# A change to a kernel

A Trainium2 kernel in Tile. Each change is traced through the code before it is run; then its result is given, and at the end why.

## The inputs

From the reference program:

~~~python
kernel_name = 'mk_perceiver_d1_seqx_r2_412ca3'
~~~

The reference program's inputs, by name, type and shape:

~~~text
x: float32 [16, 64, 512]
ctx_1024: float32 [16, 512, 512]
mask_BxS2_bf1: bool [16, 512]
L0_xattn_g_x: float32 [512]
L0_xattn_b_x: float32 [512]
L0_xattn_g_l: float32 [512]
L0_xattn_b_l: float32 [512]
L0_xattn_w_q: float32 [512, 512]
L0_xattn_w_kv: float32 [512, 1024]
L0_xattn_w_out: float32 [512, 512]
L0_xattn_g_o: float32 [512]
L0_xattn_b_o: float32 [512]
L0_attn_Wq: float32 [512, 512]
L0_attn_Wk: float32 [512, 512]
L0_attn_Wv: float32 [512, 512]
L0_attn_Wo: float32 [512, 512]
L0_attn_lambda_q1: float32 [32]
L0_attn_lambda_k1: float32 [32]
L0_attn_lambda_q2: float32 [32]
L0_attn_lambda_k2: float32 [32]
L0_attn_ln_w: float32 [64]
L0_attn_ln_b: float32 [64]
L0_ffn_w_gate: float32 [1408, 512]
L0_ffn_w_up: float32 [1408, 512]
L0_ffn_w_down: float32 [512, 1408]
~~~

## The kernel

This version passes the check below. Parts that the changes do not touch are left out, as marked.

~~~python
# ... lines 1 to 5 stand in the diff
from concourse.masks import make_identity
from concourse._compat import with_exitstack
F32 = mybir.dt.float32
F32R = mybir.dt.float32r
U32 = mybir.dt.uint32
U8 = mybir.dt.uint8
AF = mybir.ActivationFunctionType
ALU = mybir.AluOpType
AX = mybir.AxisListType
PSUM = bass.MemoryType.PSUM
DRAM = bass.MemoryType.DRAM
P = 128
D = 512
KC = D // P
B = 16
S = 64
N = 512
NJ = N // P
NT = B * S // P
FF = 1408
NF = FF // P
BLK = 16
CHUNKS = [(at, min(D, FF - at)) for at in range(0, FF, D)]
MASKED = 3.0e38
BIG = 3.4e38
# ... lines 31 to 36 stand in the diff
def f32(t):
    return t.bitcast(F32)
class Common:
    def __init__(self, ctx, tc):
        nc = tc.nc
        self.tc, self.nc = tc, nc
        const = ctx.enter_context(tc.tile_pool(name="const", bufs=1))
        self.const = const
        self.ident = const.tile([P, P], F32, tag="ident", name="ident")
        make_identity(nc, self.ident)
        self.mhalf = const.tile([P, 8], F32, tag="mhalf", name="mhalf")
# ... lines 48 to 53 stand in the diff
        self.slots = ctx.enter_context(tc.tile_pool(name="slots", bufs=1))
        self.ps_mm = ctx.enter_context(tc.tile_pool(name="ps_mm", bufs=3, space=PSUM))
        self.ps_tr = ctx.enter_context(tc.tile_pool(name="ps_tr", bufs=2, space=PSUM))
        self.ps_sim = ctx.enter_context(tc.tile_pool(name="ps_sim", bufs=1, space=PSUM))
        self.ps_av = ctx.enter_context(tc.tile_pool(name="ps_av", bufs=1, space=PSUM))
    def slot(self, n, name, dt=F32R, shape=(P, KC, D)):
        return self.slots.tile(list(shape), dt, tag=f"s{n}", name=name)
    def mm(self, name):
        return self.ps_mm.tile([P, D], F32, tag="mm", name=name)
    def tr(self, name):
        return self.ps_tr.tile([P, D], F32, tag="tr", name=name)
    def product(self, ps, parts, ks, start=True, stop=True):
        terms = [(0, 2), (0, 3), (1, 2)]
        n, last = 0, len(terms) * len(ks) - 1
        for i, j in terms:
            for k in ks:
                p = parts(k)
                self.nc.tensor.matmul(
                    ps, lhsT=p[i], rhs=p[j], start=start and n == 0, stop=stop and n == last
                )
                n += 1
    def split(self, hi, lo, src, by=None):
        self.nc.scalar.copy(hi, src)
        (by or self.nc.vector).tensor_tensor(lo, src, f32(hi), ALU.subtract)
    def halves(self, raw, hi, lo, src, by=None):
        self.nc.sync.dma_start(raw, src.rearrange("(k p) n -> p k n", p=P))
        for k in range(KC):
            self.split(hi[:, k, :], lo[:, k, :], raw[:, k, :], by)
        return hi, lo
    def rstd(self, var, n, eps, scale, name):
        nc = self.nc
        r = self.small.tile([P, n], F32, tag=f"rstd{n}", name=f"rstd_{name}")
        nc.gpsimd.tensor_scalar(r, var, scale, eps, ALU.mult, ALU.add)
        nc.gpsimd.tensor_tensor(r, r, self.mhalf[:, :n], ALU.pow)
        return r
    def moments(self, src, name, out=None):
        nc = self.nc
        st = self.small.tile([P, 6], F32, tag="st", name=f"st_{name}")
        mv = out if out is not None else self.small.tile([P, 2], F32, tag="mv", name=f"mv_{name}")
        nc.vector.bn_stats(st, src)
        nc.vector.bn_aggr(mv, st)
        r = mv[:, 1:2]
        nc.gpsimd.tensor_scalar(r, r, 1.0, LN_EPS, ALU.mult, ALU.add)
        self.last = nc.gpsimd.tensor_tensor(r, r, self.mhalf[:, :1], ALU.pow).ins
# ... lines 98 to 112 stand in the diff
        def spread(t):
            return t.unsqueeze(2).to_broadcast([P, nb, BLK])
        m = self.small.tile([P, nb], F32, tag="q_m", name=f"qm_{name}")
        s = self.small.tile([P, nb], F32, tag="q_s", name=f"qs_{name}")
        e = pool.tile([P, n], F32, tag=tag, name=f"qe_{name}")
        nc.vector.tensor_reduce(m, blocks(w), AX.X, ALU.max, apply_absolute_value=True)
# ... lines 119 to 132 stand in the diff
    def __init__(self, ctx, tc):
        pool = ctx.enter_context(tc.tile_pool(name="scratch", bufs=1, space=DRAM))
        def dram(name, shape):
            return pool.tile(shape, F32, tag=name, name=name)
        self.q = [dram(f"q_d{g}", [P, GB, KC, 2, S]) for g in range(B // GB)]
        self.k = [dram(f"k_d{g}", [P, GB, KC, 2, S]) for g in range(B // GB)]
        self.v = [dram(f"v_d{p}", [P, D]) for p in range(NT)]
        self.mr = [dram(f"mr_d{b}", [1, 2 * N]) for b in range(B)]
        self.gu = {
            (w, c): dram(f"{w}_d{c}", [P, 2, KC, n])
            for w in ("g", "u")
            for c, (_, n) in enumerate(CHUNKS)
        }
        self.dn = [dram(f"d_d{c}", [P, 2, n // P, D]) for c, (_, n) in enumerate(CHUNKS)]
class Quantise:
    def __init__(self, cm, sc, w1, w2, i):
        self.cm, self.sc, self.w1, self.w2 = cm, sc, w1, w2
        self.jobs = [(w, i["w_gate" if w == "g" else "w_up"], n, None) for n in range(NF) for w in "gu"]
        self.jobs += [("d", i["w_down"], r, c) for c in range(len(CHUNKS)) for r in range(KC)]
        self.jobs.reverse()
        self.ready = []
    def quantise(self, count=1):
        for _ in range(min(count, len(self.jobs))):
            job = which, src, r, c = self.jobs.pop()
# ... lines 157 to 163 stand in the diff
        for _ in range(min(count, len(self.ready))):
            (which, _, r, c), w = self.ready.pop(0)
            nk = KC if c is None else CHUNKS[c][1] // P
            pt = cm.tr(f"qt_{which}_{r}_{c}")
            cm.transpose_chunks(pt, w, nk)
            hl = self.w1.tile([P, 2, KC, P], F32R, tag="q_hl", name=f"qhl_{which}_{r}_{c}")[:, :, :nk, :]
            cm.split(hl[:, 0], hl[:, 1], pt[:, : nk * P].rearrange("p (k n) -> p k n", n=P))
            if which == "d":
                dst = self.sc.dn[c][:, :, :, r * P : (r + 1) * P]
            else:
                cc, off = divmod(r, KC)
                dst = self.sc.gu[which, cc][:, :, :, off * P : (off + 1) * P]
            for h in range(2):
                nc.gpsimd.dma_start(dst[:, h], f32(hl[:, h]))
class Context:
    def __init__(self, cm, sc, i, gx, bx):
        self.cm, self.sc, self.i, self.gx, self.bx = cm, sc, i, gx, bx
        self.nat, self.mv, self.raw, self.mr, self.done = {}, {}, {}, {}, {}
    def load(self, b):
        if b < B:
            self.nat[b] = self.cm.slot(11, f"nat_{b}", F32)
            self.cm.nc.sync.dma_start(self.nat[b], self.i["ctx"][b].rearrange("(p j) d -> p j d", j=NJ))
            self.mv[b] = self.cm.small.tile([P, NJ, 2], F32, tag="cmv", name=f"cmv_{b}")
    def stats(self, b, j):
        if b < B:
            nc = self.cm.nc
            st = self.cm.small.tile([P, 6], F32, tag="st", name=f"cst_{b}_{j}")
            nc.vector.bn_stats(st, self.nat[b][:, j, :])
            nc.vector.bn_aggr(self.mv[b][:, j, :], st)
    def spread(self, b):
        if b >= B:
            return
        cm, nc, mv = self.cm, self.cm.nc, self.mv.pop(b)
        self.nat.pop(b)
        self.raw[b] = cm.slot(10, f"raw_{b}", F32)
        nc.sync.dma_start(self.raw[b], self.i["ctxT"][b].rearrange("(c p) n -> p c n", p=P))
        st = cm.small.tile([P, 2, NJ], F32, tag="mrs", name=f"mrs_{b}")
        nc.gpsimd.tensor_scalar(st[:, 1, :], mv[:, :, 1], 1.0, LN_EPS, ALU.mult, ALU.add)
        nc.gpsimd.tensor_tensor(st[:, 1, :], st[:, 1, :], cm.mhalf[:, :NJ], ALU.pow)
        nc.gpsimd.tensor_copy(st[:, 0, :], mv[:, :, 0])
        with nc.allow_non_contiguous_dma(reason="a few words for each partition"):
            nc.gpsimd.dma_start(self.sc.mr[b].rearrange("o (s p j) -> p (o s) j", s=2, j=NJ), st)
        self.mr[b] = cm.slots.tile([P, 2, N], F32, tag="mr", name=f"mr_{b}")
        nc.sync.dma_start(
            self.mr[b].rearrange("p s t -> p (s t)"), self.sc.mr[b].to_broadcast([P, 2 * N])
        )
    def chunk(self, b, c):
        if b >= B:
            return
        cm, nc = self.cm, self.cm.nc
        if c == 0:
            at = 6 + 2 * (b % 2)
            self.done[b] = cm.slot(at, f"xh_{b}"), cm.slot(at + 1, f"xl_{b}")
        hi, lo = (t[:, c, :] for t in self.done[b])
        t, mr = self.raw[b][:, c, :], self.mr[b]
        g, o = self.gx[:, c : c + 1], self.bx[:, c : c + 1]
        nc.gpsimd.tensor_tensor(t, t, mr[:, 0, :], ALU.subtract)
        nc.vector.scalar_tensor_tensor(t, t, g, mr[:, 1, :], ALU.mult, ALU.mult)
        nc.scalar.activation(hi, t, AF.Identity, bias=o)
        nc.vector.scalar_tensor_tensor(lo, t, o, f32(hi), ALU.add, ALU.subtract)
        if c == KC - 1:
            self.raw.pop(b), self.mr.pop(b)
class CrossWeights:
    def __init__(self, cm, i):
        self.cm, self.i = cm, i
        for name in ("g_l", "b_l", "g_x", "b_x"):
            t = cm.const.tile([P, KC], F32, tag=name, name=name)
            setattr(self, name.replace("_", ""), t)
    def load(self, *names):
        nc = self.cm.nc
        with nc.allow_non_contiguous_dma(reason="a vector onto partitions"):
            for name in names:
                t = getattr(self, name.replace("_", ""))
                nc.sync.dma_start(t, self.i[name].rearrange("(c p) -> p c", p=P))
class SelfConstants:
    def __init__(self, cm, i):
        self.cm, self.i = cm, i
        nc, const = cm.nc, cm.const
        self.cos = const.tile([P, HEAD_DIM], F32, tag="cos", name="cos")
        self.sin = const.tile([P, HEAD_DIM], F32, tag="sin", name="sin")
        self.neglam = const.tile([P, 1], F32, tag="neglam", name="neglam")
        self.lnwb = const.tile([P, 2], F32, tag="lnwb", name="lnwb")
    def load(self):
        cm, nc, i = self.cm, self.cm.nc, self.i
        nc.sync.dma_start(self.cos, i["cos"])
        nc.sync.dma_start(self.sin, i["sin"])
        lv = cm.const.tile([P, 4, HEAD_DIM], F32, tag="lv", name="lv")
        for n, name in enumerate(("lq1", "lq2", "lk1", "lk2")):
            nc.sync.dma_start(lv[:, n, :], i[name].partition_broadcast(P))
        nc.vector.tensor_tensor(lv[:, :2, :], lv[:, :2, :], lv[:, 2:, :], ALU.mult)
        dots = cm.const.tile([P, 2], F32, tag="dots", name="dots")
        nc.vector.tensor_reduce(dots, lv[:, :2, :], AX.X, ALU.add)
        nc.scalar.activation(dots, dots, AF.Exp)
        nc.vector.tensor_tensor(self.neglam, dots[:, 1:2], dots[:, 0:1], ALU.subtract)
        nc.vector.tensor_scalar(self.neglam, self.neglam, -LAMBDA_INIT, None, ALU.add)
        with nc.allow_non_contiguous_dma(reason="a vector onto partitions"):
            for n, name in enumerate(("ln_w", "ln_b")):
                for h in range(2):
                    nc.sync.dma_start(
                        self.lnwb[h * S : (h + 1) * S, n : n + 1],
                        i[name].rearrange("(p o) -> p o", o=1),
                    )
        nc.vector.tensor_scalar_mul(self.lnwb, self.lnwb, 1.0 - LAMBDA_INIT)
def latents(tc, cm, sc, i, cw, cx, sa):
    with ExitStack() as ctx:
        _latents(ctx, tc, cm, sc, i, cw, cx, sa)
def _latents(ctx, tc, cm, sc, i, cw, cx, sa):
    nc = tc.nc
    pool = ctx.enter_context(tc.tile_pool(name="l_1", bufs=1, reuse_waits="tile"))
    for p in range(GT):
        nc.sync.dma_start(cm.x[p], i["x"][p * P : (p + 1) * P, :])
    def weight(name, hi, lo, src, by=None):
        for k in range(KC):
            raw = pool.tile([P, D], F32, tag="raw", bufs=6, name=f"raw_{name}_{k}")
            nc.sync.dma_start(raw, src[k * P : (k + 1) * P, :])
            cm.split(hi[:, k, :], lo[:, k, :], raw, by)
        return hi, lo
    wq_h = pool.tile([P, KC, D], F32R, tag="wqh", name="wqh")
    wq_l = pool.tile([P, KC, D], F32R, tag="wql", name="wql")
    w_k = cw.w_k = cm.slot(0, "wkh"), cm.slot(1, "wkl")
# ... lines 284 to 294 stand in the diff
            lns[g] = tuple(
                pool.tile([P, KC, GT * P], F32R, tag=f"ln{h}", bufs=2, name=f"ln{h}_{g}") for h in "hl"
            )
        pt = cm.tr(f"lt_{p}")
        cm.transpose_chunks(pt, zs.pop(p), KC)
# ... lines 300 to 309 stand in the diff
    def by_latent(ps):
        return ps.rearrange("p (b q) -> p b q", q=S)
    def queries(g):
        hi, lo = lns[g]
        st = pool.tile([P, GB, KC, 2, S], F32R, tag="qst", bufs=2, name=f"qst_{g}")
        for m in range(KC):
            cols = slice(m * P, (m + 1) * P)
            ps = cm.mm(f"lq_{g}_{m}")[:, : GT * P]
            cm.product(
                ps, lambda k: (wq_h[:, k, cols], wq_l[:, k, cols], hi[:, k, :], lo[:, k, :]), range(KC)
            )
            src = by_latent(ps)
            nc.scalar.mul(st[:, :, m, 0, :], src, S**-0.5)
            nc.vector.scalar_tensor_tensor(
                st[:, :, m, 1, :], src, S**-0.5, f32(st[:, :, m, 0, :]), ALU.mult, ALU.subtract
            )
        nc.gpsimd.dma_start(sc.q[g], f32(st))
    def keys(g):
        hi, lo = lns[g]
        st = pool.tile([P, GB, KC, 2, S], F32R, tag="kst", bufs=1, name=f"kst_{g}")
        for m in range(KC):
            cols = slice(m * P, (m + 1) * P)
            ps = cm.mm(f"lk_{g}_{m}")[:, : GT * P]
            cm.product(
                ps,
# ... lines 335 to 337 left out
            cm.split(st[:, :, m, 0, :], st[:, :, m, 1, :], by_latent(ps))
        nc.gpsimd.dma_start(sc.k[g], f32(st))
    def values(g):
        hi, lo = lns[g]
        for n in range(GT):
            p = g * GT + n
            rows = slice(n * P, (n + 1) * P)
            ps = cm.mm(f"lv_{p}")
            cm.product(
                ps,
                lambda k: (hi[:, k, rows], lo[:, k, rows], w_v[0][:, k, :], w_v[1][:, k, :]),
                range(KC),
            )
# ... lines 351 to 361 stand in the diff
    for g in range(last + 1):
        nxt = range((g + 1) * GT, min((g + 2) * GT, NT))
        for p in nxt:
            nc.sync.dma_start(cm.x[p], i["x"][p * P : (p + 1) * P, :])
        if g == 0:
            with tc.issue_after(cm.last):
# ... lines 368 to 376 stand in the diff
        values(g)
        if g == 0:
            for j in range(NJ):
                cx.stats(0, j)
            cx.spread(0)
            cx.load(1)
# ... lines 383 to 390 stand in the diff
    cx.spread(1)
    cx.load(2)
def cross_attention(tc, cm, sc, i, cw, cx, w1, w2, att):
    nc = tc.nc
    quant = Quantise(cm, sc, w1, w2, i)
    w_k, w_v, w_o = cw.w_k, cw.w_v, cw.w_o
    masks, qs = [], []
    for e in range(2):
# ... lines 399 to 437 stand in the diff
            ps,
            lambda k: (w_k[0][:, k, cols], w_k[1][:, k, cols], hi[:, k, :], lo[:, k, :]),
            range(KC),
        )
        kT = (w1, w2)[m % 2].tile([P, 2, N + S], F32R, tag=f"kT{m % 2}", name=f"kT_{b}_{m}")
        cm.split(kT[:, 0, ctx_cols], kT[:, 1, ctx_cols], ps)
        nc.vector.tensor_copy(kT[:, :, lat_cols], f32(st["kl"][:, m, :, :]))
        st["k", m] = kT
    def values(b, t):
        hi, lo = cx.done[b]
        cols = slice(t * P, (t + 1) * P)
        ps = cm.mm(f"pv_{b}_{t}")
        cm.product(
            ps,
# ... lines 452 to 454 left out
        v = w1.tile([P, D], F32, tag="v", bufs=4, name=f"v_{b}_{t}")
        nc.scalar.copy(v, ps)
        state[b]["v"].append(v)
    def softmax(b, m):
        st = state[b]
        e = b % 2
        q, kT = qs[e], st.pop(("k", m))
        ps = cm.ps_sim.tile([P, 2, D], F32, tag="sim", name=f"sim_{b}_{m}")
        half = (N + S) // 2
        for h in range(2):
            cols = slice(h * half, (h + 1) * half)
            cm.product(
                ps[:, h, :half],
# ... lines 468 to 511 stand in the diff
            for h in range(2):
                half = slice(h * S, (h + 1) * S)
                at = (2 * m + h) * S
                nc.tensor.matmul(
                    st["av"][half, m, :],
                    lhsT=w[:, half],
                    rhs=v[:, at : at + S],
                    start=(n == 0),
                    stop=(n == len(pairs) - 1),
                )
    def collect(b):
        p, e = divmod(b, 2)
        st = state.pop(b)
        rt = cm.small.tile([P, KC], F32, tag="rt", name=f"rt_{b}")
        nc.vector.reciprocal(rt, st["tot"])
        if e == 0:
            state["o", p] = w1.tile([P, KC, 2, S], F32, tag="o", bufs=2, name=f"o_{p}")
        o = state["o", p]
        for h in range(2):
            rows = slice(h * S, (h + 1) * S)
            nc.vector.tensor_tensor(
                o[e * S : (e + 1) * S, :, h, :],
                st["av"][rows],
                rt[rows].unsqueeze(2).to_broadcast([S, KC, S]),
                ALU.mult,
            )
# ... lines 538 to 544 stand in the diff
        ol = w2.tile([P, KC, P], F32R, tag="ol", name=f"ol_{p}")
        cm.split(oh, ol, pt.rearrange("p (k n) -> p k n", n=P))
        state["oT", p] = oh, ol
    def out_product(p):
        oh, ol = state.pop(("oT", p))
        po = cm.mm(f"po_{p}")
        cm.product(
            po, lambda k: (oh[:, k, :], ol[:, k, :], w_o[0][:, k, :], w_o[1][:, k, :]), range(KC)
        )
        z = w2.tile([P, D], F32, tag="one", name=f"oz_{p}")
        cm.normalize(z, po, f"o_{p}")
        nc.gpsimd.tensor_tensor(z, z, rows_o["g_o"], ALU.mult)
        nc.gpsimd.tensor_tensor(z, z, rows_o["b_o"], ALU.add)
        nc.gpsimd.tensor_tensor(cm.x[p], cm.x[p], z, ALU.add)
        cm.moments(cm.x[p], f"a_{p}", cm.x_mv[:, p, :])
    begin(0)
    for b in range(B):
        done = (b - 2) // 2 if b >= 2 and b % 2 == 0 else None
        for m in range(KC):
            keys(b, m)
            if m >= 1:
                softmax(b, m - 1)
# ... lines 567 to 575 stand in the diff
        begin(b + 1)
        for t in range(NJ):
            values(b, t)
            if t == 0:
                softmax(b, KC - 1)
            if t <= 1:
                turn(b, t + 2)
            if t == 2:
                turn_latents(b)
            cx.stats(b + 2, t)
            if t < (3 if b % 4 == 0 else 2):
                quant.quantise()
        cx.spread(b + 2)
        cx.load(b + 3)
# ... lines 590 to 595 left out
    out_turn(NT - 1)
    att.project(0, "Wk")
    out_product(NT - 1)
class SelfAttention:
    def __init__(self, cm, i, sa, w1, w2):
        self.cm, self.nc, self.i, self.sa, self.w1, self.w2 = cm, cm.nc, i, sa, w1, w2
        self.k_bd, self.w_bd, self.W, self.st = [], [], {}, {}
# ... lines 603 to 605 left out
    def weight(self, name, at):
        cm = self.cm
        raw = cm.slot(10, f"{name}r", F32)
        self.W[name] = cm.halves(
            raw, cm.slot(at, f"{name}h"), cm.slot(at + 1, f"{name}l"), self.i[name], self.nc.gpsimd
        )
    def begin(self):
        cm, w1 = self.cm, self.w1
        self.k_bd.append(self.zeros(cm.slot(11, "k_bd0", F32, (P, 2, KC, 4, S))))
        self.weight("Wq", 6)
        self.weight("Wk", 0)
        for n in range(2):
            tag = ("four1", "kT0")[n]
            self.w_bd.append(self.zeros(w1.tile([P, 8, P], F32, tag=tag, name=f"w_bd{n}")))
        self.norm(0)
        self.norm(1)
        self.turn(0)
        self.weight("Wv", 8)
        self.weight("Wo", 2)
        self.k_bd.append(self.zeros(cm.slot(4, "k_bd1", F32, (P, 2, KC, 4, S))))
    def rope(self, ps, name):
        nc, w1, sa = self.nc, self.w1, self.sa
        G = D // HEAD_DIM
        cos = sa.cos.unsqueeze(1).to_broadcast([P, G, HEAD_DIM])
        sin = sa.sin.rearrange("p (n two) -> p n two", two=2)
        pairs = ps.rearrange("p (g n two) -> p g n two", g=G, two=2)
        c = w1.tile([P, D], F32, tag="prT", bufs=4, name=f"rc_{name}")
        s = w1.tile([P, D], F32, tag="o", bufs=2, name=f"rs_{name}")
        turned = s.rearrange("p (g n two) -> p g n two", g=G, two=2)
# ... lines 635 to 646 left out
    def norm(self, t):
        cm = self.cm
        z = self.w2.tile([P, D], F32, tag="tri", bufs=3, name=f"z_{t}")
        cm.normalize(z, cm.x[t], f"a_{t}", cm.x_mv[:, t, :])
        self.st["z", t] = z
    def turn(self, t):
        cm, w2 = self.cm, self.w2
        pt = cm.tr(f"zt_{t}")
        cm.transpose_chunks(pt, self.st.pop(("z", t)), KC)
        zh = w2.tile([P, KC, P], F32R, tag="two_h", bufs=2, name=f"zh_{t}")
        zl = w2.tile([P, KC, P], F32R, tag="two_l", bufs=2, name=f"zl_{t}")
        cm.split(zh, zl, pt.rearrange("p (k n) -> p k n", n=P))
        self.st["zT", t] = zh, zl
    def project(self, t, name):
        zh, zl = self.st["zT", t]
        ps = self.cm.mm(f"{name}_{t}")
# ... lines 663 to 672 left out
    def turn_qk(self, t):
        cm, nc = self.cm, self.nc
        pt = cm.tr(f"kt_{t}")
        cm.transpose_chunks(pt, self.st.pop(("Wk", t)), KC)
        for s in range(4):
            rows = slice(s * 32, (s + 1) * 32)
            dst = self.k_bd[t % 2][rows, :, :, s, :].rearrange("p e c t -> p c e t")
            nc.scalar.copy(dst, pt[rows].rearrange("p (c e t) -> p c e t", c=KC, e=2))
        pt = cm.tr(f"qt_{t}")
        cm.transpose_chunks(pt, self.st.pop(("Wq", t)), KC)
        qT = self.w1.tile([P, KC, P], F32, tag="q_e", name=f"qT_{t}")
        nc.scalar.copy(qT, pt.rearrange("p (k n) -> p k n", n=P))
        self.st["qT", t] = qT
    def scores(self, t):
        qT = self.st.pop(("qT", t))
        ps = self.cm.ps_sim.tile([P, KC, 4 * S], F32, tag="sim", name=f"sc_{t}")
        for c in range(KC):
            for e in range(2):
                rows = slice(e * S, (e + 1) * S)
# ... lines 692 to 699 left out
    def softmax(self, t):
        nc, small = self.nc, self.cm.small
        sc = self.st.pop(("sc", t))
        def spread(a):
            return a.unsqueeze(2).to_broadcast([P, 16, S])
        mx = small.tile([P, 16], F32, tag="mx", name=f"mx_{t}")
        nc.vector.tensor_reduce(mx, sc, AX.X, ALU.max)
        ex = self.w1.tile([P, 16, S], F32, tag="q_hl", name=f"ex_{t}")
        nc.vector.tensor_tensor(ex, sc, spread(mx), ALU.subtract)
        nc.scalar.activation(ex, ex, AF.Exp, scale=HEAD_DIM**-0.25)
        sm = small.tile([P, 16], F32, tag="sm", name=f"sm_{t}")
        nc.vector.tensor_reduce(sm, ex, AX.X, ALU.add)
        nc.vector.reciprocal(sm, sm)
        second = sm.rearrange("p (h c) -> p h c", c=2)[:, :, 1]
        nc.vector.tensor_scalar_mul(second, second, self.sa.neglam)
        nc.vector.tensor_tensor(ex, ex, spread(sm), ALU.mult)
        both = ex.rearrange("p (h c) t -> p h c t", c=2)
        for e, by in enumerate((nc.vector, nc.gpsimd)):
            rows = slice(e * S, (e + 1) * S)
            by.tensor_tensor(
                self.w_bd[t % 2][rows, :, rows], both[rows, :, 0, :], both[rows, :, 1, :], ALU.add
            )
    def turn_w(self, t):
        cm, nc = self.cm, self.nc
        wb = self.w_bd[t % 2]
        wbT = self.w2.tile([P, 8, P], F32, tag="four0", name=f"wbT_{t}")
        for g in range(2):
            half = slice(4 * g, 4 * g + 4)
            pt = cm.tr(f"wt_{t}_{g}").rearrange("p (h n) -> p h n", n=P)
            for h in range(4):
                nc.tensor.transpose(pt[:, h, :], wb[:, 4 * g + h, :], cm.ident)
            nc.scalar.copy(wbT[:, half, :], pt)
        self.st["wT", t] = wbT
    def weigh(self, t):
        cm, nc = self.cm, self.nc
        v, wbT = self.st.pop(("v", t)), self.st.pop(("wT", t))
# ... lines 736 to 744 left out
        o = self.w1.tile([P, 8, S], F32, tag="oh", name=f"on_{t}")
        nc.scalar.activation(o, po, AF.Square)
        ms = cm.small.tile([P, 8], F32, tag="ms", name=f"ms_{t}")
        nc.vector.tensor_reduce(ms, o, AX.X, ALU.add)
        r = cm.rstd(ms, 8, RMS_EPS, 1.0 / S, f"o_{t}")
        nc.vector.tensor_tensor(o, po, r.unsqueeze(2).to_broadcast([P, 8, S]), ALU.mult)
        self.st["o", t] = o
    def turn_o(self, t):
        cm, nc, sa = self.cm, self.nc, self.sa
        o = self.st.pop(("o", t))
        pt = cm.tr(f"ot_{t}")
        cm.transpose_chunks(pt, o.rearrange("p h d -> p (h d)"), KC)
        oT = self.w2.tile([P, KC, P], F32, tag="ol", name=f"oT_{t}")
        nc.scalar.activation(
            oT,
            pt.rearrange("p (k n) -> p k n", n=P),
            AF.Identity,
# ... lines 762 to 769 stand in the diff
    def out(self, t):
        cm = self.cm
        oh, ol = self.st.pop(("oT", t))
        ps = cm.mm(f"wo_{t}")
        wh, wl = self.W["Wo"]
        cm.product(
            ps, lambda k: (oh[:, k, :], ol[:, k, :], wh[:, k, :], wl[:, k, :]), range(KC)
        )
        self.nc.vector.tensor_tensor(cm.x[t], ps, cm.x[t], ALU.add)
    def rest(self, then):
        for n in range(NT + 3):
            now = n < NT
            if 0 < n < NT:
                self.project(n, "Wq")
            if 0 <= n - 2 < NT:
                self.weigh(n - 2)
            if 0 < n < NT:
                self.project(n, "Wk")
            if n + 1 < NT:
                self.turn(n + 1)
            if 0 <= n - NT < 2:
# ... lines 791 to 796 stand in the diff
            if 0 <= n - 2 < NT:
                self.turn_o(n - 2)
            if now:
                self.scores(n)
                self.softmax(n)
            if 0 <= n - 1 < NT:
                self.turn_w(n - 1)
            if n + 2 < NT:
                self.norm(n + 2)
class FeedForward:
    def __init__(self, tc, cm, sc, w2, out):
        self.tc, self.cm, self.nc, self.sc, self.w2, self.out = tc, cm, tc.nc, sc, w2, out
        self.W, self.st = {}, {}
        self.steps = [(t, c) for t in range(2) for c in range(2)] + [(t, 2) for t in range(2)]
        self.steps += [(t, c) for t in range(2, NT) for c in range(len(CHUNKS))]
    def weights(self, c, pool=None):
        at = {
            ("g", 0): (10, 5),
            ("u", 0): (6, 7),
            ("d", 0): (0, 1),
            ("g", 1): (8, 9),
            ("u", 1): (11, 4),
            ("d", 1): (2, 3),
        }
        for w in ("g", "u", "d"):
            src = self.sc.dn[c] if w == "d" else self.sc.gu[w, c]
            for h in range(2):
                shape = list(src.shape)[:1] + list(src.shape)[2:]
                name = f"{w}T{c}{h}"
                if pool is None:
                    t = self.cm.slot(at[w, c][h], name, F32R, shape)
                else:
                    t = pool.tile(shape, F32R, tag=name, name=name)
                self.nc.sync.dma_start(f32(t), src[:, h])
                self.W[w, c, h] = t
    def norm(self, t):
# ... lines 833 to 845 stand in the diff
        t, c = s
        xh, xl = self.st["x", t]
        wh, wl = self.W[w, c, 0], self.W[w, c, 1]
        self.cm.product(
            ps, lambda k: (xh[:, k, :], xl[:, k, :], wh[:, k, :], wl[:, k, :]), range(KC)
        )
    def gate(self, n, s):
        cm = self.cm
        t, c = s
        width = CHUNKS[c][1]
        if n % 2:
            both = cm.ps_sim.tile([P, 2, D], F32, tag="sim", name=f"gu_{t}_{c}")
            self.st["gu", s] = [both[:, w, :width] for w in range(2)]
        else:
            self.st["gu", s] = [cm.mm(f"{w}_{t}_{c}")[:, :width] for w in "gu"]
        self.half(s, "g", self.st["gu", s][0])
    def up(self, s):
        nc, w2 = self.nc, self.w2
        t, c = s
        width = CHUNKS[c][1]
        pg, pu = self.st.pop(("gu", s))
        self.half(s, "u", pu)
        h = w2.tile([P, D], F32, tag="tri", bufs=3, name=f"h_{t}_{c}")[:, :width]
        nc.scalar.activation(h, pg, AF.Silu)
        nc.vector.tensor_tensor(h, pu, h, ALU.mult)
        self.cm.fp4(w2, h, width, f"h_{t}_{c}", tag="one")
        self.st["h", s] = h
    def turn_h(self, s):
        cm, w2 = self.cm, self.w2
# ... lines 875 to 877 left out
        pt = cm.tr(f"ht_{t}_{c}")
        cm.transpose_chunks(pt, self.st.pop(("h", s)), nk)
        hh = w2.tile([P, KC, P], F32R, tag="two_h", bufs=2, name=f"hh_{t}_{c}")[:, :nk, :]
        hl = w2.tile([P, KC, P], F32R, tag="two_l", bufs=2, name=f"hl_{t}_{c}")[:, :nk, :]
        cm.split(hh, hl, pt[:, :n].rearrange("p (k n) -> p k n", n=P))
        self.st["hT", s] = hh, hl
    def down(self, s):
        cm, nc = self.cm, self.nc
        t, c = s
        nk = CHUNKS[c][1] // P
        last = c == len(CHUNKS) - 1
        if c == 0:
            if t == 1:
                self.st["dn", t] = cm.mm(f"dn_{t}")
            else:
                self.st["dn", t] = cm.ps_av.tile([P, D], F32, tag="av", name=f"dn_{t}")
        ps = self.st["dn", t]
        hh, hl = self.st.pop(("hT", s))
        wh, wl = self.W["d", c, 0], self.W["d", c, 1]
        cm.product(
            ps,
# ... lines 899 to 901 left out
            stop=last,
        )
        if last:
            y = self.w2.tile([P, D], F32, tag="ol", name=f"y_{t}")
            nc.vector.tensor_tensor(y, ps, cm.x[t], ALU.add)
            nc.sync.dma_start(self.out[t * P : (t + 1) * P, :], y)
    def before(self, n):
        if n == 0:
            self.weights(0)
# ... lines 911 to 918 stand in the diff
        if s:
            self.gate(n, s)
        if 0 <= n - 2 < len(self.steps):
            self.turn_h(self.steps[n - 2])
        if s:
            self.up(s)
            if s in ((0, 0), (1, 0)) or (s[1] == 2 and 2 <= s[0] < NT - 2):
                self.norm(s[0] + 2)
        if 0 <= n - 3:
            self.down(self.steps[n - 3])
# ... lines 929 to 937 stand in the diff
    cm = Common(ctx, tc)
    sc = Scratch(ctx, tc)
    cw = CrossWeights(cm, i)
    cx = Context(cm, sc, i, cw.gx, cw.bx)
    sa = SelfConstants(cm, i)
    latents(tc, cm, sc, i, cw, cx, sa)
    w2 = ctx.enter_context(tc.tile_pool(name="work_2", bufs=1, reuse_waits="tile"))
    ff = FeedForward(tc, cm, sc, w2, out)
    with tc.tile_pool(name="work_1", bufs=1, reuse_waits="tile") as w1:
        att = SelfAttention(cm, i, sa, w1, w2)
        cross_attention(tc, cm, sc, i, cw, cx, w1, w2, att)
        att.rest(ff.before)
    ff.rest(ctx.enter_context(tc.tile_pool(name="f_w", bufs=1, reuse_waits="tile")))
_INS = {
    "x": "x",
    "ctx": "ctx_1024",
    "mask": "mask_BxS2_bf1",
    "g_x": "L0_xattn_g_x",
    "b_x": "L0_xattn_b_x",
    "g_l": "L0_xattn_g_l",
    "b_l": "L0_xattn_b_l",
    "w_q": "L0_xattn_w_q",
# ... lines 960 to 977 left out
def _rope_tables():
    import numpy as np
# ... lines 980 to 986 left out
def kernel(**inputs):
    import numpy as _np
    import concourse.bacc as _bacc
    import concourse.tile as _tile
    from concourse import mybir as _mybir
    from concourse.bass_utils import run_bass_kernel_spmd as _run
    given = {k: _np.ascontiguousarray(_np.asarray(inputs[name])) for k, name in _INS.items()}
    given["x"] = given["x"].reshape(B * S, D)
# ... lines 995 to 997 left out
    given["mask"] = given["mask"].view(_np.uint8)
# ... lines 999 to 1011 left out
~~~

## The check

Each version is built for the chip and then run in the instruction-level simulator with its race detector on. The run must end, and the outputs must be finite and agree with the reference within bounds. A version can fail by a data race, a semaphore race, a deadlock, NaN or inf, wrong values, a read of memory that it has not written, or a refusal by the build. The simulator fills memory that was never written with NaN and refuses most reads of bytes that still belong to an earlier tile. Tile gives a tile its slot at its first write; tiles of one tag take their slots in the order in which the code first writes them, while other ready work may be reordered; a deadlock over slots is found when the kernel is built. The race detector takes semaphore waits and drains, with what follows from them, as order. Queue order serves between TensorE's matmuls and transposes, except in the row-tile case below; on another engine it does not order a compute instruction's write after an earlier compute instruction's read, whatever the distance. It also counts as data races, when nothing orders them, two engines on one PSUM bank and 32-partition quadrant, reads included; two matmuls from different row tiles of one tiling mode into one bank and quadrant; and two Pool instructions in which different Q7 cores both read or both write the same 16 partitions, the cores being counted from each operand's start partition. A wait on an engine's compute instruction covers its earlier compute instructions. Most reads of SBUF or PSUM bytes last written under another tensor's name are refused, padding included.

## Change 1, to the kernel above

~~~diff
--- before.py
+++ after.py
@@ -1,5 +1,5 @@
 import math
-from contextlib import ExitStack
+from contextlib import ExitStack, contextmanager
 import concourse.bass as bass
 import concourse.tile as tile
 from concourse import mybir
@@ -31,6 +31,8 @@
 LN_EPS = 1e-5
 RMS_EPS = 1e-8
 HEAD_DIM = 32
+FIRST = 1
+SECOND = 1
 LAMBDA_INIT = 0.8 - 0.6 * math.exp(-0.3 * 12)
 MAGIC = 1.5 * 2.0**22
 SHADE = 2.0**-21
@@ -48,6 +50,8 @@
         nc.gpsimd.memset(self.mhalf, -0.5)
         self.mmagic = const.tile([P, 1], F32, tag="mmagic", name="mmagic")
         nc.gpsimd.memset(self.mmagic, -MAGIC)
+        self.masked = const.tile([P, 1], F32, tag="masked", name="masked")
+        nc.gpsimd.memset(self.masked, -MASKED)
         self.x_mv = const.tile([P, NT, 2], F32, tag="x_mv", name="x_mv")
         self.x = [const.tile([P, D], F32, tag=f"x{t}", name=f"x{t}") for t in range(NT)]
         self.small = ctx.enter_context(tc.tile_pool(name="small", bufs=4))
@@ -98,15 +102,17 @@
         return mv
     def normalize(self, dst, src, name, mv=None):
         mv = self.moments(src, name) if mv is None else mv
-        self.nc.vector.tensor_scalar(dst, src, mv[:, 0:1], mv[:, 1:2], ALU.subtract, ALU.mult)
+        return self.nc.vector.tensor_scalar(
+            dst, src, mv[:, 0:1], mv[:, 1:2], ALU.subtract, ALU.mult
+        ).ins
     def transpose_chunks(self, pt, src, n):
         for c in range(n):
             self.nc.tensor.transpose(
                 pt[:, c * P : (c + 1) * P], src[:, c * P : (c + 1) * P], self.ident
             )
-    def fp4(self, pool, w, n, name, by=None, tag="q_e"):
+    def fp4(self, pool, w, n, name, first=None, second=None, tag="q_e"):
         nc = self.nc
-        by = by or nc.vector
+        first, second = ((nc.vector, nc.gpsimd)[bool(by)] for by in (first, second))
         nb = n // BLK
         def blocks(t):
             return t.rearrange("p (n b) -> p n b", b=BLK)
@@ -119,14 +125,14 @@
         nc.vector.tensor_scalar(s, m, 1.0 / 6.0, 1e-12, ALU.mult, ALU.max)
         nc.vector.tensor_scalar(m, s, 1.0 + SHADE, None, ALU.mult)
         nc.vector.reciprocal(m, m)
-        by.tensor_tensor(blocks(w), blocks(w), spread(m), ALU.mult)
+        first.tensor_tensor(blocks(w), blocks(w), spread(m), ALU.mult)
         nc.vector.tensor_scalar(
             e.bitcast(U32), w.bitcast(U32), 0x7F800000, None, ALU.bitwise_and
         )
         nc.scalar.activation(e, e, AF.Relu, bias=self.mmagic, scale=MAGIC)
         nc.vector.scalar_tensor_tensor(w, e, MAGIC, w, ALU.add, ALU.add)
         nc.vector.scalar_tensor_tensor(w, w, MAGIC, e, ALU.subtract, ALU.subtract)
-        by.tensor_tensor(blocks(w), blocks(w), spread(s), ALU.mult)
+        second.tensor_tensor(blocks(w), blocks(w), spread(s), ALU.mult)
 GB = 4
 GT = GB // 2
 class Scratch:
@@ -157,7 +163,7 @@
             at, n = (0, D) if c is None else CHUNKS[c]
             w = self.w2.tile([P, D], F32, tag="tri", bufs=3, name=f"qw_{which}_{r}_{c}")[:, :n]
             self.cm.nc.sync.dma_start(w, src[r * P : (r + 1) * P, at : at + n])
-            self.cm.fp4(self.w1, w, n, f"{which}_{r}_{c}")
+            self.cm.fp4(self.w1, w, n, f"{which}_{r}_{c}", FIRST, SECOND)
             self.ready.append((job, w))
     def store(self, count=1):
         cm, nc = self.cm, self.cm.nc
@@ -284,11 +290,13 @@
     w_v = cw.w_v = cm.slot(2, "wvh"), cm.slot(3, "wvl")
     cw.w_o = cm.slot(4, "woh"), cm.slot(5, "wol")
     lns, zs = {}, {}
-    def norm(p):
-        z = pool.tile([P, D], F32, tag="lz", bufs=3, name=f"lz_{p}")
-        cm.normalize(z, cm.x[p], f"la_{p}")
-        cm.normalize(z, z, f"lb_{p}")
-        zs[p] = z
+    def norm(*tiles):
+        for p in tiles:
+            zs[p] = pool.tile([P, D], F32, tag="lz", bufs=4, name=f"lz_{p}")
+            cm.normalize(zs[p], cm.x[p], f"la_{p}")
+        for p in tiles:
+            last = cm.normalize(zs[p], zs[p], f"lb_{p}")
+        return last
     def turn(p):
         g, n = divmod(p, GT)
         if n == 0:
@@ -300,10 +308,7 @@
         ln = pool.tile([P, KC, P], F32, tag="ln", bufs=2, name=f"ln_{p}")
         for k in range(KC):
             src, scale, bias = pt[:, k * P : (k + 1) * P], cw.gl[:, k : k + 1], cw.bl[:, k : k + 1]
-            if g == 0 and k % 2:
-                nc.vector.tensor_scalar(ln[:, k, :], src, scale, bias, ALU.mult, ALU.add)
-            else:
-                nc.scalar.activation(ln[:, k, :], src, AF.Identity, bias=bias, scale=scale)
+            nc.scalar.activation(ln[:, k, :], src, AF.Identity, bias=bias, scale=scale)
         hi, lo = (t[:, :, n * P : (n + 1) * P] for t in lns[g])
         nc.vector.tensor_copy(hi, ln)
         nc.vector.tensor_tensor(lo, ln, f32(hi), ALU.subtract)
@@ -351,11 +356,9 @@
             vst = pool.tile([P, D], F32, tag="vst", bufs=2, name=f"vst_{p}")
             nc.scalar.copy(vst, ps)
             nc.gpsimd.dma_start(sc.v[p], vst)
-    cw.load("g_l", "b_l")
-    for n in range(GT):
-        norm(n)
-    weight("wq", wq_h, wq_l, i["w_q"])
-    cw.load("g_x", "b_x")
+    with tc.issue_after(norm(*range(GT))):
+        weight("wq", wq_h, wq_l, i["w_q"])
+    cw.load("g_l", "b_l", "g_x", "b_x")
     for n in range(GT):
         turn(n)
     last = NT // GT - 1
@@ -368,9 +371,9 @@
                 weight("wk", *w_k, i["w_kv"][:, :D], nc.gpsimd)
                 weight("wv", *w_v, i["w_kv"][:, D:], nc.gpsimd)
             cx.load(0)
+        if nxt:
+            norm(*nxt)
         queries(g)
-        for p in nxt:
-            norm(p)
         keys(g)
         for p in nxt:
             turn(p)
@@ -383,8 +386,9 @@
         elif g == 1:
             weight("wo", *cw.w_o, i["w_out"], nc.gpsimd)
         elif g == 2:
-            for c in range(KC):
-                cx.chunk(0, c)
+            with tc.issue_after(cm.last):
+                for c in range(KC):
+                    cx.chunk(0, c)
             sa.load()
     for j in range(NJ):
         cx.stats(1, j)
@@ -399,39 +403,37 @@
         t = (w2, w1)[e].tile([P, KC, 2, P], F32R, tag=f"four{e}", name=f"q{e}")
         nc.gpsimd.memset(f32(t), 0.0)
         qs.append(t)
-        t = w1.tile([P, N + S], F32, tag=f"mask{e}", name=f"mask{e}")
+        t = w1.tile([P, S + N + S], F32, tag=f"mask{e}", name=f"mask{e}")
         nc.gpsimd.memset(t, 0.0)
         masks.append(t)
     rows_o = {}
     for name in ("g_o", "b_o"):
         rows_o[name] = w2.tile([P, D], F32, tag=name, name=name)
         nc.gpsimd.dma_start(rows_o[name], i[name].partition_broadcast(P))
-    def columns_of(e):
-        return slice(S * (1 - e), S * (1 - e) + N), slice(N * e, N * e + S)
+    def columns_of(m):
+        return (slice(S, S + N), slice(0, S)) if m % 2 else (slice(0, N), slice(N, N + S))
     state = {}
     def begin(b):
         if b >= B:
             return
         p, e = divmod(b, 2)
         g, n = divmod(b, GB)
-        ctx_cols, _ = columns_of(e)
         mu = w1.tile([P, N], U8, tag="mu", name=f"mu_{b}")
         nc.sync.dma_start(mu, i["mask"][b : b + 1, :].to_broadcast([P, N]))
-        nc.vector.tensor_scalar(masks[e][:, ctx_cols], mu, 1.0, MASKED, ALU.subtract, ALU.mult)
+        nc.scalar.activation(masks[e][:, S : S + N], mu, AF.Identity, bias=cm.masked, scale=MASKED)
         for h in range(2):
             rows = slice(h * S, (h + 1) * S)
             nc.sync.dma_start(f32(qs[e][rows, :, :, rows]), sc.q[g][rows, n])
         kl = w2.tile([P, KC, 2, S], F32R, tag="two_h", bufs=2, name=f"kl_{b}")
         nc.sync.dma_start(f32(kl), sc.k[g][:, n])
-        if e == 0:
-            vl = w2.tile([P, D], F32, tag="two_l", bufs=2, name=f"vl_{p}")
-            nc.sync.dma_start(vl, sc.v[p])
-            state["vl", p] = vl
-        state[b] = dict(kl=kl, v=[], tot=cm.small.tile([P, KC], F32, tag="tot", name=f"tot_{b}"))
+        vl = w2.tile([P, D], F32, tag="two_l", bufs=2, name=f"vl_{b}")
+        for h in range(2):
+            nc.sync.dma_start(vl[h * S : (h + 1) * S, :], sc.v[p][e * S : (e + 1) * S, :])
+        state[b] = dict(kl=kl, vl=vl, v=[], tot=cm.small.tile([P, KC], F32, tag="tot", name=f"tot_{b}"))
     def keys(b, m):
         hi, lo = cx.done[b]
         st = state[b]
-        ctx_cols, lat_cols = columns_of(b % 2)
+        ctx_cols, lat_cols = columns_of(m)
         cols = slice(m * P, (m + 1) * P)
         ps = cm.mm(f"pk_{b}_{m}")
         cm.product(
@@ -468,44 +470,47 @@
                 lambda k: (q[:, m, 0, :], q[:, m, 1, :], kT[:, 0, cols], kT[:, 1, cols]),
                 range(1),
             )
-        pr = w1.tile([P, N + S], F32, tag="pr", bufs=4, name=f"pr_{b}_{m}")
+        if m % 2 == 0:
+            st["pr"] = w1.tile([P, 2, N + S], F32, tag="pr", bufs=2, name=f"pr_{b}_{m}")
+        pr = st["pr"][:, m % 2, :]
+        first = S * (1 - m % 2)
+        mask = masks[e][:, first : first + N + S]
         least = cm.small.tile([P, 1], F32, tag="least", name=f"least_{b}_{m}")
         def two(t):
             return t.rearrange("p (h n) -> p h n", h=2)
         nc.vector.tensor_tensor_reduce(
-            two(pr), ps[:, :, :half], two(masks[e]), -1.0, BIG, ALU.add, ALU.min, least
+            two(pr), ps[:, :, :half], two(mask), -1.0, BIG, ALU.add, ALU.min, least
         )
         nc.scalar.activation(
             pr, pr, AF.Exp, bias=least, scale=-1.0, accum_out=st["tot"][:, m : m + 1]
         )
-        st["pr", m] = pr
+        st["pr", m] = st["pr"]
     def turn(b, m):
         st = state[b]
-        ctx_cols, _ = columns_of(b % 2)
-        pr = st["pr", m]
+        ctx_cols, _ = columns_of(m)
+        pr = st["pr", m][:, m % 2, :]
         prT = w1.tile([P, NJ, P], F32, tag="prT", bufs=4, name=f"prT_{b}_{m}")
         pt = cm.tr(f"prt_{b}_{m}")
         cm.transpose_chunks(pt, pr[:, ctx_cols], NJ)
         nc.scalar.copy(prT, pt.rearrange("p (j q) -> p j q", q=P))
         st["prT", m] = prT
     def turn_latents(b):
-        st, e = state[b], b % 2
-        rows = slice(e * S, (e + 1) * S)
-        prl = w1.tile([P, KC, P], F32, tag="prl", name=f"prl_{b}")
-        pt = cm.tr(f"prlt_{b}").rearrange("p (m q) -> p m q", q=P)
-        for m in range(KC):
-            pr = st.pop(("pr", m))
-            nc.tensor.transpose(pt[:, m, :], pr[:, e * (N - S) : e * (N - S) + P], cm.ident)
-        nc.scalar.copy(prl[rows], pt[rows])
-        st["prl"] = prl[rows]
+        st = state[b]
+        prl = w1.tile([P, 2, P], F32, tag="prl", name=f"prl_{b}")
+        pt = cm.tr(f"prlt_{b}")[:, : 2 * P].rearrange("p (n q) -> p n q", q=P)
+        for n in range(2):
+            pr = st.pop(("pr", 2 * n)).rearrange("p m t -> p (m t)")
+            st.pop(("pr", 2 * n + 1))
+            nc.tensor.transpose(pt[:, n, :], pr[:, N : N + P], cm.ident)
+        nc.scalar.copy(prl, pt)
+        st["prl"] = prl
     def weigh(b, m):
-        p, e = divmod(b, 2)
         st = state[b]
         prT = st.pop(("prT", m))
         if m == 0:
             st["av"] = cm.ps_av.tile([P, KC, S], F32, tag="av", name=f"av_{b}")
-        rows = slice(e * S, (e + 1) * S)
-        lat = (st["prl"][:, m, :], state["vl", p][rows])
+        rows = slice(m % 2 * S, (m % 2 + 1) * S)
+        lat = (st["prl"][rows, m // 2, :], st["vl"][rows])
         pairs = [(prT[:, j, :], st["v"][j]) for j in range(NJ - 1)]
         pairs += [lat, (prT[:, NJ - 1, :], st["v"][NJ - 1])]
         for n, (w, v) in enumerate(pairs):
@@ -538,7 +543,6 @@
         cx.done.pop(b)
     def out_turn(p):
         o = state.pop(("o", p))
-        state.pop(("vl", p))
         pt = cm.tr(f"ot_{p}")
         cm.transpose_chunks(pt, o.rearrange("p m h d -> p (m h d)"), KC)
         oh = w1.tile([P, KC, P], F32R, tag="oh", name=f"oh_{p}")
@@ -567,9 +571,9 @@
             if m >= 2:
                 turn(b, m - 2)
             cx.chunk(b + 1, m)
-            if m == 1 and done is not None:
+            if m == 2 and done is not None:
                 out_turn(done)
-            if m == 2 and done is not None:
+            if m == 3 and done is not None:
                 out_product(done)
             if m >= 1:
                 quant.store()
@@ -762,8 +766,8 @@
             bias=sa.lnwb[:, 1:2],
             scale=sa.lnwb[:, 0:1],
         )
-        oh = self.w1.tile([P, KC, P], F32R, tag="pr", bufs=4, name=f"oh_{t}")
-        ol = self.w1.tile([P, KC, P], F32R, tag="pr", bufs=4, name=f"ol_{t}")
+        oh = self.w1.tile([P, KC, P], F32R, tag="pr", bufs=2, name=f"oh_{t}")
+        ol = self.w1.tile([P, KC, P], F32R, tag="pr", bufs=2, name=f"ol_{t}")
         nc.scalar.copy(oh, oT)
         nc.gpsimd.tensor_tensor(ol, oT, f32(oh), ALU.subtract)
         self.st["oT", t] = oh, ol
@@ -791,6 +795,8 @@
                 then(n - NT)
             if 0 <= n - 3:
                 self.out(n - 3)
+            if n == NT + 1:
+                then(2)
             if now:
                 self.turn_qk(n)
                 self.project(n, "Wv")
@@ -833,13 +839,13 @@
         cm, w2 = self.cm, self.w2
         z = w2.tile([P, D], F32, tag=("g_o", "b_o")[t % 2], name=f"fz_{t}")
         cm.normalize(z, cm.x[t], f"f_{t}")
-        cm.fp4(w2, z, D, f"x_{t}", self.nc.gpsimd, tag="one")
+        cm.fp4(w2, z, D, f"x_{t}", True, True, tag="one")
         self.st["z", t] = z
     def turn(self, t):
         cm, w2 = self.cm, self.w2
         pt = cm.tr(f"xt_{t}")
         cm.transpose_chunks(pt, self.st.pop(("z", t)), KC)
-        both = w2.tile([P, 2, KC, P], F32R, tag=("kT1", "four0")[t % 2], name=f"fx_{t}")
+        both = w2.tile([P, 2, KC, P], F32R, tag=("kT1", "fx1")[t % 2], name=f"fx_{t}")
         cm.split(both[:, 0], both[:, 1], pt.rearrange("p (k n) -> p k n", n=P))
         self.st["x", t] = both[:, 0], both[:, 1]
     def half(self, s, w, ps):
@@ -911,8 +917,9 @@
             self.norm(0)
             self.norm(1)
             self.turn(0)
-        else:
+        elif n == 1:
             self.weights(1)
+            self.turn(1)
         self.step(n)
     def step(self, n):
         s = self.steps[n] if n < len(self.steps) else None
@@ -929,9 +936,8 @@
         if s and (s == (1, 2) or (s[1] == 1 and 2 <= s[0] < NT - 1)):
             self.turn(s[0] + 1)
     def rest(self, pool):
-        self.turn(1)
         self.weights(2, pool)
-        for n in range(2, len(self.steps) + 3):
+        for n in range(3, len(self.steps) + 3):
             self.step(n)
 @with_exitstack
 def kernel_body(ctx: ExitStack, tc: tile.TileContext, i: dict, out: bass.AP):
~~~

### Trace

1. Hunks in order.
- Import of `contextmanager`; constants `FIRST = SECOND = 1`; const tile `masked` [P,1] memset by Pool.
- `normalize` returns its instruction; `fp4` takes `first`, `second`; `Quantise` sends both scalings to GpSimd.
- `norm(*tiles)`, tag `lz` bufs 3 to 4; `turn` applies scale and bias on ScalarE only; `weight("wq")` under `issue_after`; `norm(*nxt)` ahead of `queries`; `cx.chunk(0, c)` under `issue_after(cm.last)`.
- `masks[e]` widen to 640 columns; `columns_of` follows `m`; mask written by ScalarE; `vl` loaded per batch, tag `two_l`.
- `pr` becomes [P,2,576], bufs 2; `turn_latents` does two transposes; `weigh` takes `rows` by `m % 2`.
- `out_turn`, `out_product` move to m = 2, 3; `oh`/`ol` on tag `pr` bufs 2.
- `then(2)` at n = NT+1; `fx` tag `fx1` for odd t; `turn(1)` moves into `before(1)`; `rest` starts at step 3.

2. `fp4`. With no arguments both engines are `nc.vector`; with 1 or True both are `nc.gpsimd`. Operands `w`, `m`, `s` are SBUF and start at partition 0, so each Q7 core keeps its own 16 partitions and PSUM is untouched. Legal.

3. Mask values. `activation(masks[e][:, S:S+N], mu, Identity, bias=-MASKED, scale=MASKED)` gives 0 for mu = 1 and -3e38 for mu = 0, as the old `(mu-1)*MASKED`. `masked` is memset in `Common` before any read. The input `mu` is uint8 on ScalarE; the Trainium skill does not say whether that dtype is refused, so this remains a build risk. Columns 0:64 and 576:640 stay at the memset zero. Even m: `first = 64`, window 64:640, context then zeros, matching `columns_of` (0:512, 512:576). Odd m: `first = 0`, window 0:576, zeros then context, matching (64:576, 0:64). The layout agrees.

4. `turn_latents`. Flattened `pr` has 1152 columns; `pr[:, 512:640]` is the even m's latent columns 512:576 followed by the odd m's latent columns 576:640. After the transpose, partitions 0:64 carry even m and 64:128 odd m, which is what `st["prl"][rows, m // 2, :]` selects. `vl` holds batch e's values in both halves. `turn(b, 2)` and `turn(b, 3)` run at t = 0, 1 and `turn_latents` pops at t = 2, so keys exist when read. Values are consistent.

5. Slots of `pr` (2). Batch b allocates at m = 0 and m = 2. `pr_{b+1}_0` is written in the next batch's m loop, after `turn_latents(b)` was traced. In self-attention the loop runs `out(n-3)` before `turn_o(n-2)`, so `oh`, `ol` of the previous tile are read before the new pair is written. Two slots suffice.

6. Slots of `two_l` (2). `begin(b+1)` writes `vl_{b+1}` while `vl_b` awaits `weigh(b)`; `vl_{b-1}` was read in the previous batch. At the end `att.begin` writes `zl_0` with only `vl_15` possibly live; lines 590 to 595 are left out. No cycle appears.

7. Row tiles in `weigh`. The tile `st["av"]` is [P,4,64] fp32, 1024 bytes per partition, one bank. Per m the matmuls are j0, j1, j2, lat, j3, each for h = 0 (quadrants 0, 1) and h = 1 (quadrants 2, 3). The lat matmul has K = 64 and 64 output partitions; its row tile is its operands' start partition. Before the change `rows = slice(e*S, ...)` was constant for a batch, so all lat matmuls into one `av` tile came from one row tile. Now `rows = slice(m % 2 * S, ...)`: m = 0 uses row tile 0, m = 1 row tile 64, m = 2 row tile 0, m = 3 row tile 64, all writing `st["av"][half, m, :]` in the same bank and the same quadrants. Question: does anything order lat(m=0,h) against lat(m=1,h)? The Trainium skill page "PSUM — Partial Sum Buffer" states that different row tiles may not access one bank at once and that software must synchronise them; writes from different row tiles of one tiling mode into one bank and quadrant raise a collision. The check says queue order does not serve across row tiles.

8. Following step 7. Between lat(0,h) and lat(1,h) stand j3 of m = 0 and j0 to j2 of m = 1, K = 128 matmuls in another tiling mode, ordered only by queue. A semaphore order would need a PE wait from which lat(0)'s completion follows. The waits of weigh(1) are on `prT_{b}_1`, copied in the m loop at m = 3, on `v`, `prl`, `vl`, all produced before weigh(0) or independent of it. Slot `prT_{b}_1` reuse depends only on the previous batch. The loop calling `weigh` (590 to 595) is left out; it may interleave `values` or other work. On the printed lines no wait separates the two. For b = 0, m = 0 and m = 1, h = 0: row tiles 0 and 64, bank of `av_0`, quadrants 0 and 1. This is the counted PSUM conflict, unless the intervening full-height matmuls are taken as a fence.

9. Accumulation bits. `start=(n == 0)` on j0 clears the bank's bits for its quadrants; group m finishes before m+1 starts, so sums are intact.

10. Latents. `lz` has 4 slots; `norm(*nxt)` writes 2 tiles while the prior 2 were consumed by `turn`. `cw.load` of `g_l`, `b_l` still precedes `turn`. `issue_after` adds edges only toward earlier traced instructions. `cm.last` at g = 0 remains a Pool instruction.

11. Feed-forward order. Steps: (0,0), (0,1), (1,0), (1,1), (0,2), (1,2). `before(1)` turns tile 1 into new tag `fx1`, 4096 bytes per partition; `four0` still serves `wbT_7`, written at n = 8. `then(2)` at n = 9 follows `out(6)` and runs step 2 with `weights(0)` loaded: gate (1,0), `turn_h((0,0))`, `up`, `norm(3)` on tag `b_o`, whose `fz_1` was turned in `before(1)`; `x[3]` was finished at n = 6. `hh` on `two_h` follows `zh_7`, read at n = 7. `weights(1)` replaces slots 2, 3 of `Wo`, read by `out(6)` and `out(7)` traced later; that order is unchanged from the printed version, and `W["d",1]` DMAs wait for release on the sync queue while `out` needs no later sync DMA.

12. Space. `masks` grow 512 bytes in all, `prl` shrinks 1024, `pr` is unchanged at 9216, `fx1` adds 4096, `lz` adds 2048 in an earlier pool. The total cannot be formed from the printed lines; a refusal is possible.

13. Weighing. Layouts, slots and values close. The uint8 ScalarE input and the space growth are possible build refusals, not certain. The alternating row tiles of step 7 and 8 write one bank and quadrant with no semaphore on the printed lines, on the first batch. The forecast is a PSUM bank race in `weigh`.

Verdict before the run: it fails with a data race (chance of passing: 40 in 100).

### Result

The version failed with a data race.

~~~text
PsumBankConflict: PSUM bank conflict (core 0): PE WRITE(av_0_1500) and the earlier PE WRITE(av_0_1500) both use PSUM bank 7, partitions 0-31, and nothing orders them: the earlier instruction is PE instruction #657 and engine PE is only synchronized with PE instructions through #650. PSUM collision: two Tensor Engine matmuls from different row tiles (stationary operands at SBUF partitions 0 and 64, tiling mode 64x64) write the same PSUM bank quadrant (partitions 0-63 and 0-63) without ordering. The PE array runs different row tiles of one tiling mode concurrently; on trn2 this is NRT error 1004 (PSUM_COLLISION) at 4 or more fp32 columns per matmul and silently wrong sums at 1-2 columns.
Prior Instruction I-1507 :  PE Matmult wait:S[Activation_49]>=117 out=[dt.float32@av_0_1500_set:[[256, 64], [1, 64]]] in=[dt.float32@vl_0_1195_set:[[512, 64], [1, 64]], dt.float32@prl_0_1447_set:[[256, 64], [1, 64]]] start_tensor_calc=False stop_tensor_calc=False tile_size=(64, 64) tile_position=(0, 0) 
Current Instruction I-1517 :  PE Matmult wait:S[DMAHW4_49]>=112 out=[dt.float32@av_0_1500_set+64:[[256, 64], [1, 64]]] in=[dt.float32@vl_0_1195_set+32896:[[512, 64], [1, 64]], dt.float32@prl_0_1447_set+16384:[[256, 64], [1, 64]]] start_tensor_calc=False stop_tensor_calc=False tile_size=(64, 64) tile_position=(64, 0) 
~~~

## Trying a fix

Steps 7 and 8 found it. I-1507 is the latent product of m = 0, tile position (0, 0), and I-1517 that of m = 1, position (64, 0), at `av_0_1500_set+64`; PE is synchronized only through #650, short of #657. Every latent product should use all 128 rows, with zeros cancelling the other `m`.

~~~diff
--- before.py
+++ after.py
@@ -428,6 +428,11 @@
         nc.sync.dma_start(f32(kl), sc.k[g][:, n])
         vl = w2.tile([P, D], F32, tag="two_l", bufs=2, name=f"vl_{b}")
+        nc.gpsimd.memset(vl, 0.0)
+        vl_to = vl.rearrange("p (c o n) -> p c o n", o=2, n=P)
+        vl_from = sc.v[p].rearrange("p (c o n) -> p c o n", o=2, n=P)
         for h in range(2):
-            nc.sync.dma_start(vl[h * S : (h + 1) * S, :], sc.v[p][e * S : (e + 1) * S, :])
+            nc.sync.dma_start(
+                vl_to[h * S : (h + 1) * S, :, h, :], vl_from[e * S : (e + 1) * S, :, h, :]
+            )
         state[b] = dict(kl=kl, vl=vl, v=[], tot=cm.small.tile([P, KC], F32, tag="tot", name=f"tot_{b}"))
     def keys(b, m):
@@ -510,6 +515,5 @@
         if m == 0:
             st["av"] = cm.ps_av.tile([P, KC, S], F32, tag="av", name=f"av_{b}")
-        rows = slice(m % 2 * S, (m % 2 + 1) * S)
-        lat = (st["prl"][rows, m // 2, :], st["vl"][rows])
+        lat = (st["prl"][:, m // 2, :], st["vl"])
         pairs = [(prT[:, j, :], st["v"][j]) for j in range(NJ - 1)]
         pairs += [lat, (prT[:, NJ - 1, :], st["v"][NJ - 1])]
~~~

All products into `av` now contract 128 rows, so no 64-row tiles meet in its bank. Rows 0:64 of `vl` keep the blocks of even `m`, rows 64:128 those of odd `m`; the rest is zero and meets finite exponentials, so sums hold. No space is added. The memset becomes the first write of the `two_l` slot, in the same code position. The main risk is a second fault in the reordered FeedForward or slot order, which the early stop hid. Chance of passing: 77 in 100.

The patched version passed the check.

The run confirms that full-height latent products end the conflict and that no second fault was hidden, as the forecast had feared; the patched version was not run on a chip. This is a cure: the row tile at partition 64 is gone from these products. Both transposes per batch stay. It adds a Pool instruction ahead of the loads, since both DMAs into `vl` now follow the memset. No other printed place shows the slip.

## Why change 1 failed

The rule comes from the check and from the Trainium skill page "PSUM — Partial Sum Buffer": matmuls from different row tiles of one tiling mode may not use one bank and quadrant at once, and software must order them. Before the change, `rows = slice(e * S, (e + 1) * S)` kept one row tile for each `av` tile. The skill measured error 1004 for such pairs; whether these two overlap on a chip, with nine matmuls between them, was not run.

The trace in hindsight. Steps 7 and 8 decided it, down to the batch, the two values of `m` and the half that the check reported. Step 8 rested on the left-out loop that calls `weigh`; the two reported ids differ by ten, one m's ten matmuls, which suggests that nothing was interleaved. Its doubt is settled: the intervening K = 128 matmuls are no fence for the checker. The uint8 ScalarE input of step 3 and the space total of step 12 were accepted by the build. Steps 6 and 11 also leaned on left-out lines; the patched version keeps those slots and that order, and passed.

To carry over. When a change makes the start partition of a matmul's operands with fewer than 128 rows vary across a loop, check whether matmuls of that tiling mode from different row tiles write the same PSUM bank and quadrant with no semaphore wait or explicit drain that orders them, since TensorE queue order does not order different row tiles of one tiling mode there.
